# Gated expert-bias term of the mixture layer as one block-diagonal matmul per token chunk, with its operand setup and the constant-ready counts

A Trainium2 kernel in raw Bass, reviewed for correctness before it was run.

## The reference

~~~python
import numpy as np
import jax
import jax.numpy as jnp
def _softmax(x, axis=-1):
    return jax.nn.softmax(x, axis=axis)
def _gelu(x):
    return jax.nn.gelu(x, approximate=True)
def _silu(x):
    return jax.nn.silu(x)
def _sigmoid(x):
    return jax.nn.sigmoid(x)
def _layernorm(x, axis=-1, eps=1e-05):
    m = jnp.mean(x, axis=axis, keepdims=True)
    v = jnp.var(x, axis=axis, keepdims=True)
    return (x - m) / jnp.sqrt(v + eps)
def _scatter_add(tgt, idx, src, axis=0):
    return tgt.at[idx].add(src)
def _segment_sum(src, seg, n):
    return jax.ops.segment_sum(src, seg, n)
kernel_name = 'mk_seq_preln_d1_jaxref_r8_a54337'
def setup_inputs(seed: int=0):
    np.random.seed(seed)
    _w = jnp.asarray
    def _L0_attn_setup():
        import jax, jax.numpy as jnp
        import numpy as np
        DEPTH = 2
        DIM = 128
        SDIM = 32
        B = 32
        S = 64
        EPS = 1e-05
        def _run_selective_scan(x, Wd, bd, Wi, bi, A_log, Wo, bo):
            delta = jax.nn.softplus(jnp.einsum('bsd,dn->bsn', x, Wd) + bd)
            u = jnp.einsum('bsd,dn->bsn', x, Wi) + bi
            decay = jnp.exp(-delta * jax.nn.softplus(A_log))
            drive = delta * u
            def step(h, t):
                d, g = t
                h = d * h + g
                return (h, h)
            h0 = jnp.zeros((x.shape[0], Wd.shape[1]), x.dtype)
            final, hs = jax.lax.scan(step, h0, (decay.swapaxes(0, 1), drive.swapaxes(0, 1)))
            hs = hs.swapaxes(0, 1)
            y = jnp.einsum('bsn,nd->bsd', hs, Wo) + bo
            return (y, final)
        def _reference_tuple_inner(shot_embeddings, Wd, bd, Wi, bi, A_log, Wo, bo, Ws, bs, gamma, beta):
            hidden = shot_embeddings
            class_state = None
            for l in range(Wd.shape[0]):
                hidden, state = _run_selective_scan(hidden, Wd[l], bd[l], Wi[l], bi[l], A_log[l], Wo[l], bo[l])
                class_state = jnp.einsum('bn,nd->bd', state, Ws[l]) + bs[l]
                hidden = hidden + class_state[:, None, :]
            pooled = class_state + hidden.mean(axis=1)
            mu = pooled.mean(axis=-1, keepdims=True)
            var = pooled.var(axis=-1, keepdims=True)
            class_repr = (pooled - mu) / jnp.sqrt(var + EPS) * gamma + beta
            return (class_repr, hidden)
        key = jax.random.key(seed)
        ks = jax.random.split(key, 10)
        sc = 0.02
        return {'shot_embeddings': jax.random.normal(ks[0], (B, S, DIM), jnp.float32), 'Wd': jax.random.normal(ks[1], (DEPTH, DIM, SDIM), jnp.float32) * sc, 'bd': jnp.zeros((DEPTH, SDIM), jnp.float32), 'Wi': jax.random.normal(ks[2], (DEPTH, DIM, SDIM), jnp.float32) * sc, 'bi': jnp.zeros((DEPTH, SDIM), jnp.float32), 'A_log': jax.random.normal(ks[3], (DEPTH, SDIM), jnp.float32), 'Wo': jax.random.normal(ks[4], (DEPTH, SDIM, DIM), jnp.float32) * sc, 'bo': jnp.zeros((DEPTH, DIM), jnp.float32), 'Ws': jax.random.normal(ks[5], (DEPTH, SDIM, DIM), jnp.float32) * sc, 'bs': jnp.zeros((DEPTH, DIM), jnp.float32), 'gamma': jnp.ones((DIM,), jnp.float32), 'beta': jnp.zeros((DIM,), jnp.float32)}
    _L0_attn_in = _L0_attn_setup()
    def _L0_ffn_setup():
        import jax, jax.numpy as jnp
        import numpy as np
        B, S, D, O, E, K = (2, 256, 128, 128, 8, 2)
        key = jax.random.key(seed)
        ks = jax.random.split(key, 6)
        def w(k, shape, fan_in):
            return jax.random.normal(k, shape, jnp.float32) * fan_in ** (-0.5)
        return {'x': jax.random.normal(ks[0], (B, S, D), jnp.float32), 'gate_w': w(ks[1], (E, D), D), 'gate_b': jnp.zeros((E,), jnp.float32), 'w1': w(ks[2], (E, D, O), D), 'b1': jnp.zeros((E, O), jnp.float32), 'w2': w(ks[3], (E, O, O), O), 'b2': jnp.zeros((E, O), jnp.float32), 'w3': w(ks[4], (E, O, O), O), 'b3': jnp.zeros((E, O), jnp.float32)}
    _L0_ffn_in = _L0_ffn_setup()
    _d = {'L0_attn_shot_embeddings': _L0_attn_in['shot_embeddings'], 'L0_attn_Wd': _L0_attn_in['Wd'], 'L0_attn_bd': _L0_attn_in['bd'], 'L0_attn_Wi': _L0_attn_in['Wi'], 'L0_attn_bi': _L0_attn_in['bi'], 'L0_attn_A_log': _L0_attn_in['A_log'], 'L0_attn_Wo': _L0_attn_in['Wo'], 'L0_attn_bo': _L0_attn_in['bo'], 'L0_attn_Ws': _L0_attn_in['Ws'], 'L0_attn_bs': _L0_attn_in['bs'], 'L0_attn_gamma': _L0_attn_in['gamma'], 'L0_attn_beta': _L0_attn_in['beta'], 'L0_ffn_gate_w': _L0_ffn_in['gate_w'], 'L0_ffn_gate_b': _L0_ffn_in['gate_b'], 'L0_ffn_w1': _L0_ffn_in['w1'], 'L0_ffn_b1': _L0_ffn_in['b1'], 'L0_ffn_w2': _L0_ffn_in['w2'], 'L0_ffn_b2': _L0_ffn_in['b2'], 'L0_ffn_w3': _L0_ffn_in['w3'], 'L0_ffn_b3': _L0_ffn_in['b3']}
    _x0 = _d['L0_attn_shot_embeddings']
    _d['L0_attn_shot_embeddings'] = jax.random.normal(jax.random.fold_in(jax.random.key(seed), 1), (4, 512, 128), dtype=_x0.dtype)
    del _x0
    return _d
def reference(L0_attn_shot_embeddings, L0_attn_Wd, L0_attn_bd, L0_attn_Wi, L0_attn_bi, L0_attn_A_log, L0_attn_Wo, L0_attn_bo, L0_attn_Ws, L0_attn_bs, L0_attn_gamma, L0_attn_beta, L0_ffn_gate_w, L0_ffn_gate_b, L0_ffn_w1, L0_ffn_b1, L0_ffn_w2, L0_ffn_b2, L0_ffn_w3, L0_ffn_b3):
    def _L0_attn_ref(shot_embeddings, Wd, bd, Wi, bi, A_log, Wo, bo, Ws, bs, gamma, beta):
        import jax, jax.numpy as jnp
        import numpy as np
        DEPTH = 2
        DIM = 128
        SDIM = 32
        B = 32
        S = 64
        EPS = 1e-05
        def _run_selective_scan(x, Wd, bd, Wi, bi, A_log, Wo, bo):
            delta = jax.nn.softplus(jnp.einsum('bsd,dn->bsn', x, Wd) + bd)
            u = jnp.einsum('bsd,dn->bsn', x, Wi) + bi
            decay = jnp.exp(-delta * jax.nn.softplus(A_log))
            drive = delta * u
            def step(h, t):
                d, g = t
                h = d * h + g
                return (h, h)
            h0 = jnp.zeros((x.shape[0], Wd.shape[1]), x.dtype)
            final, hs = jax.lax.scan(step, h0, (decay.swapaxes(0, 1), drive.swapaxes(0, 1)))
            hs = hs.swapaxes(0, 1)
            y = jnp.einsum('bsn,nd->bsd', hs, Wo) + bo
            return (y, final)
        def _reference_tuple_inner(shot_embeddings, Wd, bd, Wi, bi, A_log, Wo, bo, Ws, bs, gamma, beta):
            hidden = shot_embeddings
            class_state = None
            for l in range(Wd.shape[0]):
                hidden, state = _run_selective_scan(hidden, Wd[l], bd[l], Wi[l], bi[l], A_log[l], Wo[l], bo[l])
                class_state = jnp.einsum('bn,nd->bd', state, Ws[l]) + bs[l]
                hidden = hidden + class_state[:, None, :]
            pooled = class_state + hidden.mean(axis=1)
            mu = pooled.mean(axis=-1, keepdims=True)
            var = pooled.var(axis=-1, keepdims=True)
            class_repr = (pooled - mu) / jnp.sqrt(var + EPS) * gamma + beta
            return (class_repr, hidden)
        return _reference_tuple_inner(shot_embeddings, Wd, bd, Wi, bi, A_log, Wo, bo, Ws, bs, gamma, beta)[1]
    def _L0_ffn_ref(x, gate_w, gate_b, w1, b1, w2, b2, w3, b3):
        import jax, jax.numpy as jnp
        import numpy as np
        B, S, D, O, E, K = (2, 256, 128, 128, 8, 2)
        probs = jax.nn.softmax(x @ gate_w.T + gate_b, axis=-1)
        _, topi = jax.lax.top_k(probs, K)
        onehot = jax.nn.one_hot(topi, E, dtype=probs.dtype)
        cw = jnp.einsum('bske,bsk->bse', onehot, probs[..., :K])
        out = jnp.zeros(x.shape[:2] + (O,), x.dtype)
        for e in range(E):
            h = jax.nn.relu(x @ w1[e] + b1[e])
            h = jax.nn.relu(h @ w2[e] + b2[e])
            h = h @ w3[e] + b3[e]
            out = out + cw[..., e:e + 1] * h
        return out
    x = L0_attn_shot_embeddings
    x = x + _L0_attn_ref(_layernorm(x, axis=-1), L0_attn_Wd, L0_attn_bd, L0_attn_Wi, L0_attn_bi, L0_attn_A_log, L0_attn_Wo, L0_attn_bo, L0_attn_Ws, L0_attn_bs, L0_attn_gamma, L0_attn_beta)
    x = x + _L0_ffn_ref(_layernorm(x, axis=-1), L0_ffn_gate_w, L0_ffn_gate_b, L0_ffn_w1, L0_ffn_b1, L0_ffn_w2, L0_ffn_b2, L0_ffn_w3, L0_ffn_b3)
    return x
_drawn_inputs = setup_inputs
def setup_inputs(seed=0):
    import zlib
    import numpy as np
    out = dict(_drawn_inputs(seed))
    spreads = {'L0_attn_bd': (0.0, 2.0),
     'L0_attn_bi': (0.0, 0.1),
     'L0_attn_bo': (0.0, 0.1),
     'L0_attn_bs': (0.0, 0.1),
     'L0_attn_gamma': (1.0, 0.2),
     'L0_attn_beta': (0.0, 0.1),
     'L0_ffn_gate_b': (0.0, 0.1),
     'L0_ffn_b1': (0.0, 0.744),
     'L0_ffn_b2': (0.0, 0.517),
     'L0_ffn_b3': (0.0, 0.353)}
    factors = {'L0_attn_Wd': 30.323}
    for name, (base, spread) in spreads.items():
        noise = np.random.default_rng([zlib.crc32(name.encode()), seed]).standard_normal(out[name].shape)
        drawn = base * np.exp(spread * noise) if base else spread * noise
        out[name] = jnp.asarray(drawn.astype(out[name].dtype))
    for name, factor in factors.items():
        out[name] = (out[name] * factor).astype(out[name].dtype)
    return out
~~~

## The kernel before

This version failed with a data race:

~~~text
PsumBankConflict: PSUM bank conflict (core 0): PE WRITE(bank6) and the earlier PE WRITE(bank6) both use PSUM bank 6, partitions 0-31, and nothing orders them: the earlier instruction is PE instruction #118 and engine PE is only synchronized with PE instructions through #117. PSUM collision: two Tensor Engine matmuls from different row tiles (stationary operands at SBUF partitions 0 and 32, tiling mode 32x128) write the same PSUM bank quadrant (partitions 0-127 and 0-127) without ordering. The PE array runs different row tiles of one tiling mode concurrently; on trn2 this is NRT error 1004 (PSUM_COLLISION) at 4 or more fp32 columns per matmul and silently wrong sums at 1-2 columns. Order the two with a semaphore wait, or put them on different banks. (neuron-cc's scheduler fences such pairs, in a pass concourse does not run; Tile serializes the accesses to each PSUM bank.)
Prior Instruction I-1405 :  PE Matmult wait:S[cwT_done]>=1 out=[dt.float32@bank6_set:[[512, 128], [1, 128]]] in=[dt.float32@b3r_set:[[128, 8], [1, 128]], dt.float32@cwT_set:[[512, 8], [1, 128]]] start_tensor_calc=True stop_tensor_calc=True tile_size=(32, 128) tile_position=(0, 0) 
Current Instruction I-1406 :  PE Matmult out=[dt.float32@bank6_set+128:[[512, 128], [1, 128]]] in=[dt.float32@b3r_set+4096:[[128, 8], [1, 128]], dt.float32@cwT_set+16384:[[512, 8], [1, 128]]] start_tensor_calc=True stop_tensor_calc=True tile_size=(32, 128) tile_position=(32, 0) 
~~~

~~~python
from contextlib import ExitStack
import concourse.bass as bass
from concourse import mybir
F32 = mybir.dt.float32
F16 = mybir.dt.float16
ALU = mybir.AluOpType
ACT = mybir.ActivationFunctionType
AX = mybir.AxisListType
P = 128
B, S, D = 4, 512, 128
N = 32
L = 2
E = 8
J = S // P
ITEMS = J * E
EPS = 1e-5
FAR = -1e30
R_B1, R_B2, R_GW, R_BO, R_BS, R_BD, R_BI, R_A = 0, E, 2 * E, 3 * E, 3 * E + L, 3 * E + 2 * L, 3 * E + 3 * L, 3 * E + 4 * L
ROWS = 3 * E + 5 * L
def program(nc, x_in, Wd, bd, Wi, bi, A_log, Wo, bo, Ws, bs, gate_w, gate_b, w1, b1, w2, b2, w3, b3, out):
    with ExitStack() as ctx:
        def sb(name, shape, dt=F32):
            return ctx.enter_context(nc.sbuf_tensor(name, shape, dt))
        def sem(name):
            return ctx.enter_context(nc.semaphore(name))
        bank = [ctx.enter_context(nc.psum_tensor(f"bank{i}", [P, 512], F32)) for i in range(8)]
        ZD, ZI = bank[0], bank[1]
        TR1 = bank[2:6]
        PROJ = bank[2:6]
        MISC, CROW = bank[6], bank[6]
        COMP = bank[7]
        TR2 = bank[6:8]
        GATE, CWT, B3P = bank[4], bank[5], bank[6:8]
        Z1, Z2, Y = bank[0:2], bank[2:4], bank[4:6]
        ident = sb("ident", [P, P])
        blocks = sb("blocks", [P, P])
        ones = sb("ones", [L, P])
        eps = sb("eps", [P, 1])
        first = sb("first", [P, E])
        rows = sb("rows", [ROWS, P])
        cols = sb("cols", [P, ROWS])
        wdi = sb("wdi", [P, L, 2, N])
        wos0 = sb("wos0", [2 * N, D])
        wosT = sb("wosT", [P, 2, B, N])
        wdi1 = sb("wdi1", [P, 2, B, N])
        bobs = sb("bobs", [L, D])
        bsum0 = sb("bsum0", [P, 1])
        comp = sb("comp", [P, 2, 2, P])
        wo1 = sb("wo1", [P, B, D])
        ws1 = sb("ws1", [P, B, D])
        const2 = sb("const2", [P, 2])
        bias2 = sb("bias2", [P, 2])
        spa = sb("spa", [P, 4, L])
        nspa = sb("nspa", [P, L])
        gw16 = sb("gw16", [P, 2, E], F16)
        gb = sb("gb", [P, E])
        b3r = sb("b3r", [P, D])
        xt = sb("xt", [P, J, B, D])
        stats = sb("stats", [P, 8, 4, 6])
        mv = sb("mv", [P, 8, 4, 2])
        lnv = sb("lnv", [P, 8, 4])
        rstd = sb("rstd", [P, 8, 4])
        nmr = sb("nmr", [P, 8, 4])
        xn = sb("xn", [P, 2, 4, D])
        xnT = sb("xnT", [P, B, S])
        absz = sb("absz", [P, S])
        expz = sb("expz", [P, S])
        logz = sb("logz", [P, S])
        posz = sb("posz", [P, S])
        delta = sb("delta", [P, S])
        decay = sb("decay", [P, S])
        drive = sb("drive", [P, S])
        hs = sb("hs", [P, L, S])
        last = sb("last", [P, P])
        wf = sb("wf", [P, 3, E, D])
        wh = sb("wh", [P, 3, E, D], F16)
        wl = sb("wl", [P, 3, E, D], F16)
        xh = sb("xh", [P, J, 512], F16)
        xl = sb("xl", [P, J, 512], F16)
        r1 = sb("r1", [P, 4, 512])
        h1 = sb("h1", [P, 4, 512], F16)
        l1 = sb("l1", [P, 4, 512], F16)
        r2 = sb("r2", [P, 4, 512])
        h2 = sb("h2", [P, 4, 512], F16)
        l2 = sb("l2", [P, 4, 512], F16)
        T = J * B
        lg = sb("lg", [P, T, E])
        lg2 = sb("lg2", [P, T, E])
        m1 = sb("m1", [P, T])
        m2 = sb("m2", [P, T])
        eq = sb("eq", [P, T, E])
        sc = sb("sc", [P, T, E])
        ms = sb("ms", [P, T])
        top1 = sb("top1", [P, T, E])
        top2 = sb("top2", [P, T, E])
        ex = sb("ex", [P, T, E])
        den = sb("den", [P, T])
        pr = sb("pr", [P, T, 2])
        cw = sb("cw", [P, T, 32])
        cwT = sb("cwT", [P, J, P])
        x_here = [sem(f"x_here{b}") for b in range(B)]
        w_here = [sem(f"w_here{i}") for i in range(3)]
        rows_here, wdi_here, wos_here, bobs_here = sem("rows_here"), sem("wdi_here"), sem("wos_here"), sem("bobs_here")
        blockw_here, gb_here, b3_here = sem("blockw_here"), sem("gb_here"), sem("b3_here")
        pool_const = sem("pool_const")
        ln_stat, ln_log, ln_rstd, ln_nmr, ln_norm, ln_tr, ln_hi, ln_lo = (
            sem(n) for n in ("ln_stat", "ln_log", "ln_rstd", "ln_nmr", "ln_norm", "ln_tr", "ln_hi", "ln_lo"))
        rowsT_mm, cols_done, wosT_mm, wosT_done, comp_mm, comp_done = (
            sem(n) for n in ("rowsT_mm", "cols_done", "wosT_mm", "wosT_done", "comp_mm", "comp_done"))
        a_act, a_done = sem("a_act"), sem("a_done")
        z_mm, z_abs, z_exp, z_log, z_delta, z_decay, z_pos, z_drive, scanned, bias_mm, bias_done = (
            sem(n) for n in ("z_mm", "z_abs", "z_exp", "z_log", "z_delta", "z_decay", "z_pos", "z_drive", "scanned",
                             "bias_mm", "bias_done"))
        last_done, crow_mm, proj_mm, x1_done = sem("last_done"), sem("crow_mm"), sem("proj_mm"), sem("x1_done")
        gate_mm, gate_sub, gate_exp, cw_done, cwT_mm, cwT_done, b3_mm, b3_added = (
            sem(n) for n in ("gate_mm", "gate_sub", "gate_exp", "cw_done", "cwT_mm", "cwT_done", "b3_mm", "b3_added"))
        wh_done, wl_done = sem("wh_done"), sem("wl_done")
        dve = sem("dve")
        z1_mm, z2_mm, y_mm = sem("z1_mm"), sem("z2_mm"), sem("y_mm")
        r1_done, h1_done, l1_done, r2_done, h2_done = (
            sem(n) for n in ("r1_done", "h1_done", "l1_done", "r2_done", "h2_done"))
        l2_pool, l2_dve, y_used = sem("l2_pool"), sem("l2_dve"), sem("y_used")
        stored = sem("stored")
        block = ctx.enter_context(nc.Block())
        def at(item, plus=1):
            c, k = item
            return c * E + (k + plus)
        def back(c, k, lag):
            return (c, k - lag) if k >= lag else (c - 1, k - lag + E)
        def real(item):
            c, k = item
            return not isinstance(c, int) or 0 <= c * E + k < ITEMS
        def wait(eng, s, value):
            if not isinstance(value, int) or value > 0:
                eng.wait_ge(s, value)
        def wait_l2(eng, item, plus=1):
            c, k = item[0], item[1] + plus - 1
            if k < 0:
                c, k = c - 1, k + E
            if isinstance(c, int) and c < 0:
                return
            wait(eng, l2_pool, c * (E // 2) + (k // 2 + 1))
            wait(eng, l2_dve, c * (E // 2) + ((k + 1) // 2))
        def over_items(eng, step, lag):
            for k in range(E):
                step(0, k)
            with eng.Fori(1, J) as c:
                for k in range(E):
                    step(c, k)
            for k in range(lag):
                step(J, k)
        def ln_tile(g, t):
            return xt[:, t, g, :] if g < B else xt[:, g - B, t, :]
        @block.sync
        def _(sp):
            for b in range(B):
                sp.dma_start(xt[:, :, b, :], x_in[b].rearrange("(j p) d -> p j d", p=P)).then_inc(x_here[b], 16)
            for i, w in enumerate((w1, w2, w3)):
                sp.dma_start(wf[:, i, :, :], w.rearrange("e d o -> d e o")).then_inc(w_here[i], 16)
            for c in range(J):
                sp.wait_ge(y_used, (c + 1) * E)
                sp.dma_start(out[:, c * P:(c + 1) * P, :].rearrange("b p d -> p b d"), xt[:, c, :, :]).then_inc(stored, 16)
            sp.wait_ge(stored, 16 * J)
        @block.gpsimd
        def _(pool):
            pool.memset(ident[:, :], 0.0).then_inc(pool_const, 1)
            pool.memset(wo1[:, :, :], 0.0).then_inc(pool_const, 1)
            pool.memset(ws1[:, :, :], 0.0).then_inc(pool_const, 1)
            pool.wait_ge(pool_const, 1)
            pool.affine_select(out=ident[:, :], in_=ident[:, :], compare_op=ALU.not_equal, fill=1.0, base=0,
                               pattern=[[-1, P]], channel_multiplier=1).then_inc(pool_const, 1)
            pool.wait_ge(pool_const, 3)
            for b in range(B):
                pool.dma_start(wo1[b * N:(b + 1) * N, b, :], Wo[1]).then_inc(blockw_here, 16)
                pool.dma_start(ws1[b * N:(b + 1) * N, b, :], Ws[1]).then_inc(blockw_here, 16)
            for b in range(B):
                pool.dma_start(b3r[b * 32:b * 32 + E, :], b3).then_inc(b3_here, 16)
            pool.dma_start(gb[:, :], gate_b.partition_broadcast(P)).then_inc(gb_here, 16)
            pool.memset(ones[:, :], 1.0)
            pool.memset(eps[:, :], EPS)
            pool.memset(cw[:, :, :], 0.0)
            for e in range(E):
                done = pool.memset(first[:, e:e + 1], float(E - e))
            done.then_inc(pool_const, 1)
            for i in range(3):
                pool.wait_ge(wh_done, i + 1)
                pool.tensor_tensor(wl[:, i, :, :], wf[:, i, :, :], wh[:, i, :, :], ALU.subtract).then_inc(wl_done, 1)
            def step(c, k):
                item = (c, k)
                if real(item):
                    pool.wait_ge(r1_done, at(item))
                    pool.wait_ge(h1_done, at(item))
                    wait(pool, z2_mm, at(item, -3))
                    pool.tensor_tensor(l1[:, k % 4, :], r1[:, k % 4, :], h1[:, k % 4, :], ALU.subtract).then_inc(l1_done, 1)
                item = back(c, k, 3)
                if real(item) and item[1] % 2 == 0:
                    q = item[1] % 4
                    pool.wait_ge(h2_done, at(item))
                    wait(pool, y_mm, at(item, -3))
                    pool.tensor_tensor(l2[:, q, :], r2[:, q, :], h2[:, q, :], ALU.subtract).then_inc(l2_pool, 1)
            over_items(pool, step, 3)
        @block.scalar
        def _(act):
            act.preload_act_table_set("natural_log_exp_and_others")
            for r, v in ((R_BD, bd), (R_BI, bi), (R_A, A_log)):
                for b in range(B):
                    act.dma_start(rows[r:r + L, b * N:(b + 1) * N], v).then_inc(rows_here, 16)
            for r, v in ((R_B1, b1), (R_B2, b2), (R_GW, gate_w), (R_BO, bo), (R_BS, bs)):
                act.dma_start(rows[r:r + v.shape[0], :], v).then_inc(rows_here, 16)
            act.dma_start(wdi[:, :, 0, :], Wd.rearrange("l d n -> d l n")).then_inc(wdi_here, 16)
            act.dma_start(wdi[:, :, 1, :], Wi.rearrange("l d n -> d l n")).then_inc(wdi_here, 16)
            act.dma_start(wos0[0:N, :], Wo[0]).then_inc(wos_here, 16)
            act.dma_start(wos0[N:2 * N, :], Ws[0]).then_inc(wos_here, 16)
            act.dma_start(bobs[0:1, :], bo[1:2, :]).then_inc(bobs_here, 16)
            act.dma_start(bobs[1:2, :], bs[1:2, :]).then_inc(bobs_here, 16)
            def normalise(g):
                act.wait_ge(ln_stat, g + 1)
                act.activation(lnv[:, g, :], mv[:, g, :, 1], ACT.Ln, bias=eps[:, :]).then_inc(ln_log, 1)
                act.wait_ge(ln_log, g + 1)
                act.activation(rstd[:, g, :], lnv[:, g, :], ACT.Exp, scale=-0.5).then_inc(ln_rstd, 1)
                act.wait_ge(ln_nmr, g + 1)
                if g >= 2:
                    act.wait_ge(ln_tr, g - 1)
                for t in range(4):
                    done = act.activation(xn[:, g % 2, t, :], ln_tile(g, t), ACT.Identity, bias=nmr[:, g, t:t + 1],
                                          scale=rstd[:, g, t:t + 1])
                done.then_inc(ln_norm, 1)
            act.wait_ge(pool_const, 5)
            for g in range(B):
                normalise(g)
                if g >= 1:
                    act.wait_ge(ln_tr, g)
                    act.activation(xnT[:, g - 1, :], TR1[g - 1][:, :], ACT.Copy).then_inc(ln_hi, 1)
            act.wait_ge(ln_tr, B)
            act.activation(xnT[:, B - 1, :], TR1[B - 1][:, :], ACT.Copy).then_inc(ln_hi, 1)
            act.wait_ge(cols_done, 1)
            act.activation(spa[:, 0, :], cols[:, R_A:R_A + L], ACT.Abs).then_inc(a_act, 1)
            act.wait_ge(a_act, 1)
            act.activation(spa[:, 1, :], spa[:, 0, :], ACT.Exp, scale=-1.0).then_inc(a_act, 1)
            act.wait_ge(a_act, 2)
            act.activation(spa[:, 2, :], spa[:, 1, :], ACT.Ln, bias=1.0).then_inc(a_act, 1)
            for l in range(L):
                act.wait_ge(z_mm, l + 1)
                if l == 1:
                    act.wait_ge(bias_done, 1)
                bias_d = cols[:, R_BD:R_BD + 1] if l == 0 else bias2[:, 0:1]
                act.activation(absz[:, :], ZD[:, :], ACT.Abs, bias=bias_d).then_inc(z_abs, 1)
                act.wait_ge(z_abs, l + 1)
                act.activation(expz[:, :], absz[:, :], ACT.Exp, scale=-1.0).then_inc(z_exp, 1)
                act.wait_ge(z_exp, l + 1)
                act.activation(logz[:, :], expz[:, :], ACT.Ln, bias=1.0).then_inc(z_log, 1)
                act.wait_ge(z_delta, l + 1)
                if l == 0:
                    act.wait_ge(a_done, 1)
                act.activation(decay[:, :], delta[:, :], ACT.Exp, scale=nspa[:, l:l + 1]).then_inc(z_decay, 1)
                for i in ((0, 1), (2,))[l]:
                    act.wait_ge(w_here[i], 16)
                    act.activation(wh[:, i, :, :], wf[:, i, :, :], ACT.Copy).then_inc(wh_done, 1)
            def hi(j):
                act.wait_ge(ln_tr, B + j + 1)
                act.activation(xh[:, j, :], TR2[j % 2][:, :], ACT.Copy).then_inc(ln_hi, 1)
            for j in range(J):
                normalise(B + j)
                if j >= 1:
                    hi(j - 1)
            hi(J - 1)
            act.wait_ge(gate_sub, 1)
            act.activation(ex[:, :, :], lg2[:, :, :], ACT.Exp).then_inc(gate_exp, 1)
            def step(c, k):
                item = (c, k)
                if real(item):
                    act.wait_ge(z1_mm, at(item))
                    wait(act, l1_done, at(item, -3))
                    act.activation(r1[:, k % 4, :], Z1[k % 2][:, :], ACT.Relu, bias=cols[:, R_B1 + k:R_B1 + k + 1]).then_inc(r1_done, 1)
                    wait(act, z2_mm, at(item, -3))
                    act.activation(h1[:, k % 4, :], Z1[k % 2][:, :], ACT.Relu, bias=cols[:, R_B1 + k:R_B1 + k + 1]).then_inc(h1_done, 1)
                item = back(c, k, 2)
                if real(item):
                    e = item[1]
                    act.wait_ge(z2_mm, at(item))
                    wait_l2(act, item, -3)
                    act.activation(r2[:, e % 4, :], Z2[e % 2][:, :], ACT.Relu, bias=cols[:, R_B2 + e:R_B2 + e + 1]).then_inc(r2_done, 1)
            over_items(act, step, 2)
        @block.vector
        def _(v):
            steps = [0]
            def then(done):
                steps[0] += 1
                done.then_inc(dve, 1)
                v.wait_ge(dve, steps[0])
            def statistics(g):
                for t in range(4):
                    done = v.bn_stats(stats[:, g, t, :], ln_tile(g, t))
                then(done)
                for t in range(4):
                    done = v.bn_aggr(mv[:, g, t, :], stats[:, g, t, :])
                done.then_inc(ln_stat, 1)
            def shift(g):
                v.wait_ge(ln_rstd, g + 1)
                v.wait_ge(ln_stat, g + 1)
                v.scalar_tensor_tensor(nmr[:, g, :], mv[:, g, :, 0], -1.0, rstd[:, g, :], ALU.mult, ALU.mult).then_inc(ln_nmr, 1)
            then(v.memset(blocks[:, :], 0.0))
            for b in range(B):
                v.memset(blocks[b * N:(b + 1) * N, b * N:(b + 1) * N], 1.0)
            for g in range(B):
                v.wait_ge(x_here[g], 16)
                statistics(g)
                shift(g)
            v.wait_ge(rowsT_mm, 1)
            v.tensor_copy(cols[:, :], MISC[:, 0:ROWS]).then_inc(cols_done, 1)
            v.wait_ge(cols_done, 1)
            v.tensor_tensor(bsum0[:, :], cols[:, R_BO:R_BO + 1], cols[:, R_BS:R_BS + 1], ALU.add)
            then(v.tensor_copy(gw16[:, 0, :], cols[:, R_GW:R_GW + E]))
            v.tensor_tensor(gw16[:, 1, :], cols[:, R_GW:R_GW + E], gw16[:, 0, :], ALU.subtract)
            v.wait_ge(wdi_here, 32)
            v.tensor_copy(wdi1[:, :, :, :], wdi[:, 1, :, :].unsqueeze(2).to_broadcast([P, 2, B, N]))
            v.wait_ge(wosT_mm, 1)
            v.tensor_copy(wosT[:, :, :, :], MISC[:, 64:64 + 2 * N].rearrange("p (w n) -> p w n", w=2).unsqueeze(2).to_broadcast([P, 2, B, N])).then_inc(wosT_done, 1)
            v.wait_ge(a_act, 3)
            then(v.scalar_tensor_tensor(spa[:, 3, :], cols[:, R_A:R_A + L], 0.0, spa[:, 2, :], ALU.max, ALU.add))
            v.tensor_scalar(nspa[:, :], spa[:, 3, :], -1.0, None, ALU.mult).then_inc(a_done, 1)
            for l in range(L):
                v.wait_ge(z_abs, l + 1)
                if l == 1:
                    v.wait_ge(bias_done, 1)
                bias_d = cols[:, R_BD:R_BD + 1] if l == 0 else bias2[:, 0:1]
                bias_i = cols[:, R_BI:R_BI + 1] if l == 0 else bias2[:, 1:2]
                v.tensor_scalar(posz[:, :], ZD[:, :], bias_d, 0.0, ALU.add, ALU.max).then_inc(z_pos, 1)
                v.wait_ge(z_pos, l + 1)
                v.wait_ge(z_log, l + 1)
                v.tensor_tensor(delta[:, :], posz[:, :], logz[:, :], ALU.add).then_inc(z_delta, 1)
                v.wait_ge(z_delta, l + 1)
                v.scalar_tensor_tensor(drive[:, :], ZI[:, :], bias_i, delta[:, :], ALU.add, ALU.mult).then_inc(z_drive, 1)
                v.wait_ge(z_drive, l + 1)
                v.wait_ge(z_decay, l + 1)
                v.tensor_tensor_scan(hs[:, l, :], decay[:, :], drive[:, :], 0.0, ALU.mult, ALU.add).then_inc(scanned, 1)
                if l == 0:
                    v.wait_ge(comp_mm, 1)
                    v.tensor_tensor(comp[:, :, :, :].rearrange("p w k n -> p (w k) n"),
                                    COMP[:, :].rearrange("p (q n) -> p q n", q=4),
                                    blocks[:, :].unsqueeze(1).to_broadcast([P, 4, P]), ALU.mult)
                    v.tensor_tensor(const2[:, :], MISC[:, 128:130], cols[:, R_BD + 1:R_BI + 2:L], ALU.add).then_inc(comp_done, 1)
                    v.wait_ge(comp_done, 1)
                    v.wait_ge(bias_mm, 1)
                    v.tensor_tensor(bias2[:, :], MISC[:, 132:134], const2[:, :], ALU.add).then_inc(bias_done, 1)
            v.wait_ge(scanned, L)
            v.tensor_copy(last[:, :], hs[:, 1, S - 1:S].to_broadcast([P, P])).then_inc(last_done, 1)
            v.wait_ge(crow_mm, 1)
            crow = CROW[:, :].rearrange("p (b d) -> p b d", b=B)
            for j in range(J):
                done = v.tensor_tensor(xt[:, j, :, :], xt[:, j, :, :], crow, ALU.add)
            done.then_inc(x1_done, 1)
            v.wait_ge(x1_done, 1)
            def lo(j):
                v.wait_ge(ln_hi, B + j + 1)
                v.tensor_tensor(xl[:, j, :], TR2[j % 2][:, :], xh[:, j, :], ALU.subtract).then_inc(ln_lo, 1)
            for j in range(J):
                v.wait_ge(proj_mm, j + 1)
                then(v.tensor_tensor(xt[:, j, :, :], xt[:, j, :, :], PROJ[j][:, :].rearrange("p (b d) -> p b d", b=B), ALU.add))
                statistics(B + j)
                shift(B + j)
                if j >= 1:
                    lo(j - 1)
            lo(J - 1)
            def over_e(t):
                return t[:, :].unsqueeze(2).to_broadcast([P, T, E])
            firsts = first[:, :].unsqueeze(1).to_broadcast([P, T, E])
            v.wait_ge(gate_mm, 1)
            v.wait_ge(gb_here, 16)
            then(v.tensor_tensor(lg[:, :, :], GATE[:, 0:T * E].rearrange("p (t e) -> p t e", e=E),
                                 gb[:, :].unsqueeze(1).to_broadcast([P, T, E]), ALU.add))
            then(v.tensor_reduce(m1[:, :], lg[:, :, :], AX.X, ALU.max))
            v.tensor_tensor(lg2[:, :, :], lg[:, :, :], over_e(m1), ALU.subtract).then_inc(gate_sub, 1)
            then(v.tensor_tensor(eq[:, :, :], lg[:, :, :], over_e(m1), ALU.is_equal))
            then(v.tensor_tensor(sc[:, :, :], eq[:, :, :], firsts, ALU.mult))
            then(v.tensor_reduce(ms[:, :], sc[:, :, :], AX.X, ALU.max))
            then(v.tensor_tensor(top1[:, :, :], sc[:, :, :], over_e(ms), ALU.is_equal))
            v.wait_ge(gate_exp, 1)
            then(v.scalar_tensor_tensor(lg2[:, :, :], top1[:, :, :], FAR, lg[:, :, :], ALU.mult, ALU.add))
            then(v.tensor_reduce(m2[:, :], lg2[:, :, :], AX.X, ALU.max))
            then(v.tensor_tensor(eq[:, :, :], lg2[:, :, :], over_e(m2), ALU.is_equal))
            then(v.tensor_tensor(sc[:, :, :], eq[:, :, :], firsts, ALU.mult))
            then(v.tensor_reduce(ms[:, :], sc[:, :, :], AX.X, ALU.max))
            v.tensor_tensor(top2[:, :, :], sc[:, :, :], over_e(ms), ALU.is_equal)
            then(v.tensor_reduce(den[:, :], ex[:, :, :], AX.X, ALU.add))
            then(v.reciprocal(den[:, :], den[:, :]))
            then(v.tensor_tensor(pr[:, :, :], ex[:, :, 0:2], den[:, :].unsqueeze(2).to_broadcast([P, T, 2]), ALU.mult))
            v.tensor_tensor(top1[:, :, :], top1[:, :, :], pr[:, :, 0:1].to_broadcast([P, T, E]), ALU.mult)
            then(v.tensor_tensor(top2[:, :, :], top2[:, :, :], pr[:, :, 1:2].to_broadcast([P, T, E]), ALU.mult))
            v.tensor_tensor(cw[:, :, 0:E], top1[:, :, :], top2[:, :, :], ALU.add).then_inc(cw_done, 1)
            v.wait_ge(cwT_mm, 1)
            v.tensor_copy(cwT[:, :, :], CWT[:, :].rearrange("p (j q) -> p j q", j=J)).then_inc(cwT_done, 1)
            for j in range(J):
                v.wait_ge(b3_mm, j + 1)
                v.tensor_tensor(xt[:, j, :, :], xt[:, j, :, :], B3P[j % 2][:, :].rearrange("p (b d) -> p b d", b=B), ALU.add).then_inc(b3_added, 1)
            v.wait_ge(b3_added, J)
            v.wait_ge(cw_done, 1)
            def step(c, k):
                item = (c, k)
                if real(item):
                    q = k % 4
                    v.wait_ge(r2_done, at(item))
                    wait(v, y_mm, at(item, -3))
                    v.tensor_copy(h2[:, q, :], r2[:, q, :]).then_inc(h2_done, 1)
                    if k % 2 == 1:
                        v.wait_ge(h2_done, at(item))
                        v.tensor_tensor(l2[:, q, :], r2[:, q, :], h2[:, q, :], ALU.subtract).then_inc(l2_dve, 1)
                item = back(c, k, 2)
                if real(item):
                    chunk, e = item
                    v.wait_ge(y_mm, at(item))
                    wait(v, y_used, at(item, 0))
                    for t in range(B):
                        y = xt[:, chunk, t, :]
                        done = v.scalar_tensor_tensor(y, Y[e % 2][:, t * D:(t + 1) * D], cw[:, chunk * B + t, e:e + 1], y, ALU.mult, ALU.add)
                    done.then_inc(y_used, 1)
            over_items(v, step, 2)
        @block.tensor
        def _(pe):
            pe.wait_ge(pool_const, 5)
            pe.wait_ge(rows_here, 16 * 17)
            pe.transpose(MISC[:, 0:ROWS], rows[:, :], ident[0:ROWS, 0:ROWS]).then_inc(rowsT_mm, 1)
            def transposes(g, to):
                pe.wait_ge(ln_norm, g + 1)
                for t in range(4):
                    done = pe.transpose(to[:, t * P:(t + 1) * P], xn[:, g % 2, t, :], ident[:, :])
                done.then_inc(ln_tr, 1)
            for b in range(B):
                transposes(b, TR1[b])
            pe.wait_ge(cols_done, 1)
            pe.wait_ge(wos_here, 32)
            pe.transpose(MISC[:, 64:64 + 2 * N], wos0[:, :], ident[0:2 * N, 0:2 * N]).then_inc(wosT_mm, 1)
            pe.wait_ge(wdi_here, 32)
            for b in range(B):
                pe.wait_ge(ln_hi, b + 1)
                for kind, z in enumerate((ZD, ZI)):
                    done = pe.matmul(z[b * N:(b + 1) * N, :], wdi[:, 0, kind, :], xnT[:, b, :], start=True, stop=True)
            done.then_inc(z_mm, 1)
            pe.wait_ge(wosT_done, 1)
            for w in range(2):
                pe.matmul(COMP[:, w * 2 * P:(w + 1) * 2 * P], wosT[:, w, :, :], wdi1[:, :, :, :], start=True, stop=True)
            for kind in range(2):
                done = pe.matmul(MISC[:, 128 + kind:129 + kind], wdi1[:, kind, :, :], bsum0[:, :], start=True, stop=True)
            done.then_inc(comp_mm, 1)
            pe.wait_ge(comp_done, 1)
            pe.wait_ge(scanned, 1)
            pe.wait_ge(z_drive, 1)
            for kind in range(2):
                done = pe.matmul(MISC[:, 132 + kind:133 + kind], comp[:, 1, kind, :], hs[:, 0, S - 1:S], start=True, stop=True)
            done.then_inc(bias_mm, 1)
            for kind, z in enumerate((ZD, ZI)):
                done = pe.matmul(z[:, :], comp[:, 0, kind, :], hs[:, 0, :], start=True, stop=True)
            done.then_inc(z_mm, 1)
            pe.wait_ge(bobs_here, 32)
            pe.wait_ge(blockw_here, 16 * 2 * B)
            pe.wait_ge(bias_done, 1)
            for b in range(B):
                pe.matmul(CROW[:, b * D:(b + 1) * D], ones[:, :], bobs[:, :], start=b == 0, stop=False, skip_group_check=True)
            pe.wait_ge(last_done, 1)
            pe.matmul(CROW[:, :], last[:, :], ws1[:, :, :], start=False, stop=True, skip_group_check=True).then_inc(crow_mm, 1)
            for j in range(J):
                pe.matmul(PROJ[j][:, :], hs[:, 1, j * P:(j + 1) * P], wo1[:, :, :], start=True, stop=True).then_inc(proj_mm, 1)
            def gate(j):
                pe.wait_ge(ln_lo, j + 1)
                for t in range(4):
                    to = GATE[:, (j * B + t) * E:(j * B + t + 1) * E]
                    tok = slice(t * P, (t + 1) * P)
                    pe.matmul(to, xh[:, j, tok], gw16[:, 0, :], start=True, stop=False)
                    pe.matmul(to, xl[:, j, tok], gw16[:, 0, :], start=False, stop=False)
                    done = pe.matmul(to, xh[:, j, tok], gw16[:, 1, :], start=False, stop=True)
                return done
            pe.wait_ge(x1_done, 1)
            for j in range(J):
                if j >= 2:
                    pe.wait_ge(ln_lo, j - 1)
                transposes(B + j, TR2[j % 2])
            pe.wait_ge(ln_stat, B + J)
            for j in range(J):
                done = gate(j)
            done.then_inc(gate_mm, 1)
            def step(c, k):
                item = (c, k)
                if real(item):
                    wait(pe, r1_done, at(item, -1))
                    wait(pe, h1_done, at(item, -1))
                    z = Z1[k % 2][:, :]
                    pe.matmul(z, wh[:, 0, k, :], xh[:, c, :], start=True, stop=False)
                    pe.matmul(z, wl[:, 0, k, :], xh[:, c, :], start=False, stop=False)
                    pe.matmul(z, wh[:, 0, k, :], xl[:, c, :], start=False, stop=True).then_inc(z1_mm, 1)
                item = back(c, k, 2)
                if real(item):
                    e, q = item[1], item[1] % 4
                    wait(pe, r2_done, at(item, -1))
                    pe.wait_ge(h1_done, at(item))
                    z = Z2[e % 2][:, :]
                    pe.matmul(z, wh[:, 1, e, :], h1[:, q, :], start=True, stop=False)
                    pe.matmul(z, wl[:, 1, e, :], h1[:, q, :], start=False, stop=False)
                    pe.wait_ge(l1_done, at(item))
                    pe.matmul(z, wh[:, 1, e, :], l1[:, q, :], start=False, stop=True).then_inc(z2_mm, 1)
                item = back(c, k, 4)
                if real(item):
                    e, q = item[1], item[1] % 4
                    wait(pe, y_used, at(item, -1))
                    pe.wait_ge(h2_done, at(item))
                    wait_l2(pe, item)
                    for t in range(4):
                        y, tok = Y[e % 2][:, t * D:(t + 1) * D], slice(t * P, (t + 1) * P)
                        pe.matmul(y, h2[:, q, tok], wh[:, 2, e, :], start=True, stop=False)
                        pe.matmul(y, h2[:, q, tok], wl[:, 2, e, :], start=False, stop=False)
                        done = pe.matmul(y, l2[:, q, tok], wh[:, 2, e, :], start=False, stop=True)
                    done.then_inc(y_mm, 1)
            pe.wait_ge(wl_done, 3)
            pe.wait_ge(b3_here, 16 * B)
            def first_steps(c, k):
                step(c, k)
                if isinstance(c, int) and c == 0 and k == 1:
                    pe.wait_ge(cw_done, 1)
                    for j in range(J):
                        done = pe.transpose(CWT[:, j * P:(j + 1) * P], cw[:, j * B:(j + 1) * B, :], ident[:, :])
                    done.then_inc(cwT_mm, 1)
                    pe.wait_ge(cwT_done, 1)
                    for j in range(J):
                        if j >= 2:
                            pe.wait_ge(b3_added, j - 1)
                        for t in range(B):
                            done = pe.matmul(B3P[j % 2][:, t * D:(t + 1) * D], cwT[32 * t:32 * t + E, j, :],
                                             b3r[32 * t:32 * t + E, :], start=True, stop=True)
                        done.then_inc(b3_mm, 1)
            over_items(pe, first_steps, 4)
_INS = ["L0_attn_shot_embeddings", "L0_attn_Wd", "L0_attn_bd", "L0_attn_Wi", "L0_attn_bi", "L0_attn_A_log", "L0_attn_Wo",
        "L0_attn_bo", "L0_attn_Ws", "L0_attn_bs", "L0_ffn_gate_w", "L0_ffn_gate_b", "L0_ffn_w1", "L0_ffn_b1", "L0_ffn_w2",
        "L0_ffn_b2", "L0_ffn_w3", "L0_ffn_b3"]
def kernel(**inputs):
    import numpy as _np
    import concourse.bacc as _bacc
    from concourse.bass_utils import run_bass_kernel_spmd as _run
    nc = _bacc.Bacc("TRN2", target_bir_lowering=False, num_devices=1)
    arrays, args = {}, []
    for name in _INS:
        a = _np.ascontiguousarray(inputs[name])
        arrays[f"in_{name}"] = a
        args.append(nc.dram_tensor(f"in_{name}", a.shape, mybir.dt.from_np(a.dtype), kind="ExternalInput").ap())
    args.append(nc.dram_tensor("result", [B, S, D], F32, kind="ExternalOutput").ap())
    program(nc, *args)
    r = _run(nc, [arrays], core_ids=[0])
    return r.results[0]["result"]
~~~

## The change

The gated sum of the third-layer expert biases is formed on the Tensor engine and added to the residual before DVE's expert loop starts. The four batches' copies of `b3` now sit in a zero-filled block-diagonal operand `b3d`, at partitions `32*b..32*b+7` and columns of batch `b`. One 128-row matmul against the transposed gate weights `cwT[:, j, :]` then fills the whole bank for chunk `j`. It replaces four 8-row matmuls that occupied different row tiles of the array and wrote one bank. The extra zero fill on GpSimd raises each later `pool_const` threshold by one.

~~~diff
--- before.py
+++ after.py
@@ -53,9 +53,9 @@
         spa = sb("spa", [P, 4, L])
         nspa = sb("nspa", [P, L])
         gw16 = sb("gw16", [P, 2, E], F16)
         gb = sb("gb", [P, E])
-        b3r = sb("b3r", [P, D])
+        b3d = sb("b3d", [P, B, D])
         xt = sb("xt", [P, J, B, D])
         stats = sb("stats", [P, 8, 4, 6])
         mv = sb("mv", [P, 8, 4, 2])
         lnv = sb("lnv", [P, 8, 4])
@@ -165,17 +165,18 @@
         def _(pool):
             pool.memset(ident[:, :], 0.0).then_inc(pool_const, 1)
             pool.memset(wo1[:, :, :], 0.0).then_inc(pool_const, 1)
             pool.memset(ws1[:, :, :], 0.0).then_inc(pool_const, 1)
+            pool.memset(b3d[:, :, :], 0.0).then_inc(pool_const, 1)
             pool.wait_ge(pool_const, 1)
             pool.affine_select(out=ident[:, :], in_=ident[:, :], compare_op=ALU.not_equal, fill=1.0, base=0,
                                pattern=[[-1, P]], channel_multiplier=1).then_inc(pool_const, 1)
-            pool.wait_ge(pool_const, 3)
+            pool.wait_ge(pool_const, 4)
             for b in range(B):
                 pool.dma_start(wo1[b * N:(b + 1) * N, b, :], Wo[1]).then_inc(blockw_here, 16)
                 pool.dma_start(ws1[b * N:(b + 1) * N, b, :], Ws[1]).then_inc(blockw_here, 16)
             for b in range(B):
-                pool.dma_start(b3r[b * 32:b * 32 + E, :], b3).then_inc(b3_here, 16)
+                pool.dma_start(b3d[b * 32:b * 32 + E, b, :], b3).then_inc(b3_here, 16)
             pool.dma_start(gb[:, :], gate_b.partition_broadcast(P)).then_inc(gb_here, 16)
             pool.memset(ones[:, :], 1.0)
             pool.memset(eps[:, :], EPS)
             pool.memset(cw[:, :, :], 0.0)
@@ -224,9 +225,9 @@
                 for t in range(4):
                     done = act.activation(xn[:, g % 2, t, :], ln_tile(g, t), ACT.Identity, bias=nmr[:, g, t:t + 1],
                                           scale=rstd[:, g, t:t + 1])
                 done.then_inc(ln_norm, 1)
-            act.wait_ge(pool_const, 5)
+            act.wait_ge(pool_const, 6)
             for g in range(B):
                 normalise(g)
                 if g >= 1:
                     act.wait_ge(ln_tr, g)
@@ -416,9 +417,9 @@
                     done.then_inc(y_used, 1)
             over_items(v, step, 2)
         @block.tensor
         def _(pe):
-            pe.wait_ge(pool_const, 5)
+            pe.wait_ge(pool_const, 6)
             pe.wait_ge(rows_here, 16 * 17)
             pe.transpose(MISC[:, 0:ROWS], rows[:, :], ident[0:ROWS, 0:ROWS]).then_inc(rowsT_mm, 1)
             def transposes(g, to):
                 pe.wait_ge(ln_norm, g + 1)
@@ -521,12 +522,9 @@
                     pe.wait_ge(cwT_done, 1)
                     for j in range(J):
                         if j >= 2:
                             pe.wait_ge(b3_added, j - 1)
-                        for t in range(B):
-                            done = pe.matmul(B3P[j % 2][:, t * D:(t + 1) * D], cwT[32 * t:32 * t + E, j, :],
-                                             b3r[32 * t:32 * t + E, :], start=True, stop=True)
-                        done.then_inc(b3_mm, 1)
+                        pe.matmul(B3P[j % 2][:, :], cwT[:, j, :], b3d[:, :, :], start=True, stop=True).then_inc(b3_mm, 1)
             over_items(pe, first_steps, 4)
 _INS = ["L0_attn_shot_embeddings", "L0_attn_Wd", "L0_attn_bd", "L0_attn_Wi", "L0_attn_bi", "L0_attn_A_log", "L0_attn_Wo",
         "L0_attn_bo", "L0_attn_Ws", "L0_attn_bs", "L0_ffn_gate_w", "L0_ffn_gate_b", "L0_ffn_w1", "L0_ffn_b1", "L0_ffn_w2",
         "L0_ffn_b2", "L0_ffn_w3", "L0_ffn_b3"]
~~~

## The check

The check is the build for the chip, then a run in the instruction-level simulator with its race detector on. The run must end, and the outputs must be finite and agree with the reference within bounds. The ways it can end:

A. it passes
B. a data race: two accesses to the same memory (SBUF, PSUM or DRAM) that nothing orders, a PSUM bank conflict among them
C. a semaphore race: a wait that different increments can meet, or an increment or clear that is not ordered with a wait and can change what the wait sees
D. deadlock or hang: instructions wait on each other for ever, whether the build finds the cycle, the simulator stops, or the run times out
E. NaN or inf turns up in an output or on the way
F. wrong values: finite, but they differ from the reference by more than the check allows
G. a read of memory that was never written or still holds another tile's data, or an access out of bounds
H. the build refuses the kernel: no space, an operand or instruction that the hardware rules do not allow, or a check of the builder such as low-precision accumulation
I. the chip stops the program with an error

## The review, before the run

**The reported conflict.** The old matmuls contracted over partitions 0, 32, 64 and 96 into one bank, so they were four row tiles with nothing ordering them. The new line `pe.matmul(B3P[j % 2][:, :], cwT[:, j, :], b3d[:, :, :], start=True, stop=True)` contracts all 128 partitions. Only one row tile exists, and there is one write per bank per trip. The Trainium skill's PSUM page limits this collision between TensorE writes to different row tiles. Earlier PE writes to banks 6 and 7 are full-height transposes.

**Algebra and shapes.** `cwT[32*t+e, j, p]` equals `cw[p, j*B+t, e]`. `b3d[32*b+e, b, :]` is `b3[e, :]` and zero elsewhere. The result at `[p, (b d)]` is the gated bias for batch `b`, which matches the reader's `(b d)` view. Rows with `e >= 8` are finite on both sides, from `pool.memset(cw…)` and `pool.memset(b3d…)`, so no NaN enters through a zero product. The output is 512 fp32 columns, exactly one bank, and `wo1` already uses the same 3-D moving operand.

**`pool_const`.** Four memsets give 1–4, `affine_select` gives 5, and the last `first` memset gives 6. The DMAs into `wo1`, `ws1` and `b3d` follow `pool.wait_ge(pool_const, 4)`, so all fills are done. ACT and PE wait for 6. All increments come from one in-order engine, so no other increment can meet a wait.

**`b3_here`.** Four DMAs of 16 are waited at 64 by PE before the loop.

**Banks 6/7.** Their last readers are `hi` on ACT and `lo` on DVE. `lo` waits `ln_hi`, and PE waits `ln_lo` up to 4 in `gate`. Chunks 2 and 3 wait `b3_added` 1 and 2, which are the adds that read the same bank. Banks 6 and 7 are not used afterwards.

**Banks 4/5.** DVE finishes with GATE before `cw_done`. It finishes with CWT before `cwT_done`. PE waits both before the first Y.

**Expert loop, barely reached by the earlier run.** For item i:
- Z1 waits `r1_done` and `h1_done` >= i-1, so ACT has left the bank of item i-2.
- Z2 waits `r2_done` for item i-2, and Y waits `y_used` for item i-2.
- `r1` reuse waits `l1_done` >= i-3. `h1` and `l1` reuse wait `z2_mm` >= i-3. `h2` and `l2` reuse wait `y_mm` >= i-3.
- `r2` reuse waits `wait_l2(act, item, -3)`, which is item i-4. Even items count on `l2_pool` (`k//2+1`), odd ones on `l2_dve` (`(k+1)//2`). Each includes the `h2` copy, since both l2 producers wait `h2_done`.
- Accumulation into `xt` waits `y_used` >= i, and item 0 follows `b3_added` >= 4.

**Loop edges.** At c=1, k=0 the lagged items are (0,6), (0,5) and (0,4), and every register threshold is positive. Tails of 2, 3, 2 and 4 steps drain exactly 32 items.

**Progress.** PE step i needs ACT and DVE work from items at least two back, and Pool step i-1 for an even l2. The newest PE work that Pool step i-1 needs is Z1 of item i-1. DVE step i needs PE step i+2, which needs DVE step i-2. There is no cycle. The B3 ping-pong cannot block, because DVE is already in its b3 loop.

**Output.** The store of chunk c waits `y_used` >= 8(c+1), and DVE never writes that chunk again.

**Numerics.** The fp16 hi/lo products drop only the lo·lo term. Gating by `probs[..., :2]` matches `ex[:, :, 0:2]`. The layer-1 folding through `comp`, `const2` and `bias2` agrees algebraically with the reference. A near-tie in top-2 could flip a token, but logit error near 1e-6 over 2048 tokens makes that unlikely.

**Space.** `b3d` adds 1.5 KiB per partition to roughly 120 KiB.

**Least trusted place.** The `Fori` bodies, where waits and slices depend on a register and which the earlier run never reached.

A 0.80, B 0.05, C 0.02, D 0.04, E 0.01, F 0.05, G 0.01, H 0.01, I 0.01

Forecast: A

## The result

The version passed the check.

## Why

**The conflict is gone because there is one row tile and one write per chunk.** The earlier run stopped on two matmuls into bank 6. Their operands count out as follows: `cwT_set` at offset 0 is `j=0, t=0`, and `cwT_set+16384` is 32 rows of 512 elements, so `j=0, t=1`. They sat at `tile_position=(0, 0)` and `(32, 0)`, and the four batches' matmuls alternated across such tiles with no wait between them.

The new line, `pe.matmul(B3P[j % 2][:, :], cwT[:, j, :], b3d[:, :, :], start=True, stop=True)`, contracts all 128 partitions and writes the bank once per chunk. Splitting `b3d` by batch again, with row slices at 0, 32, 64 and 96 into the same bank, would restore the reported pair (not run).

The `CROW` matmuls make a useful contrast. They also put several writes into bank 6 without a wait between all of them, but the two-row `ones` matmuls all start at partition 0 and the last one takes 128 rows. They come before the failing pair in PE order, and the earlier run did not report them.

**Zero rows stay harmless.** The old matmuls read only `cwT[32 * t:32 * t + E, j, :]`. The new one reads all 128 rows, so rows with `e >= 8` now enter the sum. They are finite because `pool.memset(cw[:, :, :], 0.0)` fills `cw` before the transpose and `pool.memset(b3d[:, :, :], 0.0)` fills the other side. Without the second fill the matmul would read a part of `b3d` that was never written (not run). The same fill supplies the zeros that keep one batch's gate weights out of another batch's columns.

**The fill precedes the loads.** The increments on `pool_const` are four fills (1 to 4), `affine_select` (5) and the last `first` memset (6). The wait before the DMAs is 4, which includes the `b3d` fill. Left at 3, it could pass before that fill finished, and the `b3` load would be unordered with it (not run).

**The consumers' threshold.** ACT waits for 6 before it reads `eps`. Left at 5, the wait is met by `affine_select`, while the fills of `ones`, `eps`, `cw` and `first` may still be under way (not run). PE also waits for 64 on `b3_here` before the expert loop.

**Banks 6 and 7 in turn.** Chunks 0 and 1 rest on `pe.wait_ge(ln_lo, j + 1)` in `gate`, which reaches 4 after both readers of `TR2` have finished. Chunks 2 and 3 wait for `b3_added` at 1 and 2, which are the adds that read the same bank.

**The expert loop.** The change does not touch its waits. In PE order only steps 0 and 1 precede the failing matmuls, so most of the loop first ran in the passing version. Its bank and ring reuse counts are those the review lists, and the detector reported none of them.

**Not settled.** The pass gives no error size. It does not show how far the top-2 choice or the fp16 split stands from the bound, nor which individual wait could be weakened.

## On a chip

The run leaves the numerics on silicon open: the Trainium skill's ScalarE page, "ScalarE: Activation LUTs", reports measured `Exp` errors of up to 165 ULP, and this kernel builds `rstd`, softplus and the gating softmax from `Ln` and `Exp`. Nothing shown says whether the simulator reproduces those errors, or whether a close top-2 choice would survive them.

## The review in hindsight

The forecast was right. The deciding step was to read the tool's complaint as a matter of row tiles and to note that the new matmul "contracts all 128 partitions", then to recount `pool_const` as 1 to 6 and check that each waiter's threshold had moved.

The review also saw that rows with `e >= 8` now enter the product and named both fills that keep them finite.

Two statements were looser than the code. "Earlier PE writes to banks 6 and 7 are full-height transposes" holds only for the `TR2` writes just before. Bank 6 earlier took the 34-row `rows` transpose, the 64-row `wos0` transpose and the two-row `ones` matmuls, all starting at partition 0. And "logit error near 1e-6" was given without a derivation, so the pass supports the outcome but not that number.

## What to carry to other kernels

When several small contractions share one PSUM bank, compare the start partitions of their stationary operands: different row tiles of one tiling mode writing one bank quadrant need an order between them, as the Trainium skill's PSUM page and the earlier run both show. Folding them into one full-height contraction removes the pair, but it makes every padding row and off-diagonal block an input, so check that the block operand is zero outside its blocks, that the other operand is finite there, and that both fills are ordered before the loads and the reads. When a fill is added to a shared counting semaphore, recount every threshold on it, the producer's own wait included.
